# A change to a kernel

A Trainium2 kernel in raw Bass. Each change is traced through the code before it is run; then its result is given, and at the end why.

## The inputs

From the reference program:

~~~python
kernel_name = 'mk_gnn_resnorm_d4_gnn_r16_6ef9b5'
~~~

The reference program's inputs, by name, type and shape:

~~~text
x: float32 [3125, 512]
src: int32 [50000]
dst: int32 [50000]
edge_attr_4: float32 [50000, 4]
edge_weight: float32 [50000]
L0_gnn_W: float32 [512, 512]
L0_gnn_W_edge: float32 [4, 512]
L0_gnn_att_src: float32 [4, 128]
L0_gnn_att_dst: float32 [4, 128]
L0_gnn_att_edge: float32 [4, 128]
L0_gnn_bias: float32 [512]
L0_gnn_gamma: float32 [512]
L0_gnn_beta: float32 [512]
L1_gnn_W1: float32 [512, 256]
L1_gnn_b1: float32 [256]
L1_gnn_W2: float32 [256, 512]
L1_gnn_b2: float32 [512]
L2_gnn_W_self: float32 [512, 512]
L2_gnn_b_self: float32 [512]
L2_gnn_W_neigh: float32 [512, 512]
L2_gnn_b_neigh: float32 [512]
L3_gnn_weight: float32 [512, 512]
L3_gnn_bias: float32 [512]
~~~

## The kernel

This version passes the check below. Parts that the changes do not touch are left out, as marked.

~~~python
from contextlib import ExitStack
import concourse.bass as bass
from concourse import mybir
FP = mybir.dt.float32
I32 = mybir.dt.int32
BF = mybir.dt.bfloat16
ALU = mybir.AluOpType
ACT = mybir.ActivationFunctionType
AX = mybir.AxisListType
P = 128
N_NODES, F, HEADS, N_EDGES, HID = 3125, 512, 4, 50000, 256
C = F // HEADS
NT = -(-N_NODES // P)
NODES_PAD = NT * P
LAST_ROWS = N_NODES - (NT - 1) * P
BT = 8
G = 4
EC = -(-N_EDGES // (P * G)) * G
GROUPS = EC // G
EDGES_PAD = P * EC
NB = NT + 1
HOT_COLS, CNT_COLS, ROW_GROUPS, LOW_ROWS = 28, 14, 7, 98
ROW_EDGES = ROW_GROUPS * G * P
assert EC % HOT_COLS == 0 and EC % LOW_ROWS == 0 and EC % CNT_COLS == 0 and GROUPS % ROW_GROUPS == 0
PAIRS_USED = -(-N_EDGES // P) + NT
TILES = -(-PAIRS_USED // (4 * BT)) * 4 * BT
TILES_PAD = TILES + 3 * BT
SLOTS = P * EC
UNUSED = SLOTS + EDGES_PAD - N_EDGES
SPAN = 512
ROWS_T = SLOTS // SPAN
# ... lines 32 to 34 left out
REC, REC_SRC = 8, 4
R_LOCAL, R_OTHER, R_W, R_DST, R_EA = 0, 1, 2, 3, 4
R_HEAD, R_ROW = 1, 3
LAG = 4
T_NODES, T_NEED, T_PLACE, T_DONE = 0, 32, 64, 96
NEG_SLOPE, EPS_BN, EPS_LN, EPS_DEN, EPS_NORM = 0.2, 1e-5, 1e-5, 1e-16, 1e-12
MASKED = -1e30
BIG = 1e30
# ... lines 43 to 48 stand in the diff
    def __init__(self, eng, sem, base=0):
        self.eng, self.sem, self.base, self.n = eng, sem, base, 0
    def run(self, instruction):
        instruction.then_inc(self.sem, 1)
        self.n += 1
        self.eng.wait_ge(self.sem, self.base + self.n)
def in_turn(eng, *stages, peel=0):
# ... lines 56 to 69 left out
def edge_steps(eng, begin, step):
    begin()
    with eng.Fori(0, TILES // BT // 4) as i:
        for q in range(4):
            for n in range(BT):
                step(i * 4 + q, q, n)
def later(g, q, n, by):
    return g + (n + by) // BT, (q + (n + by) // BT) % 4, (n + by) % BT
def uses4(t, q, each):
# ... lines 79 to 87 stand in the diff
    for to, value in zip(held, values):
        eng.reg_alu(to, value, 1, op=ALU.max)
    return held
def node_tiles(nc, engine, table, j):
    return registers(nc, engine, table, T_NODES, j, 0, NT)
class Scope:
    def __init__(self, nc, name):
        self.nc, self.name, self.ctx, self.sems = nc, name, ExitStack(), []
    def __enter__(self):
        return self
    def __exit__(self, *exc):
        if self.sems and exc[0] is None:
# ... lines 100 to 102 left out
    def sb(self, name, shape, dt=FP):
        return self.ctx.enter_context(self.nc.sbuf_tensor(f"{self.name}_{name}", shape, dt))
    def ps(self, name, shape):
        return self.ctx.enter_context(self.nc.psum_tensor(f"{self.name}_{name}", shape, FP))
    def sem(self, name):
        self.sems.append(self.nc.alloc_semaphore(f"{self.name}_{name}"))
        return self.sems[-1]
# ... lines 110 to 114 left out
        sem = self.sems[self.used % n]
# ... lines 116 to 121 left out
        for i, sem in enumerate(self.sems[:self.used]):
            eng.wait_ge(sem, (self.used - i + n - 1) // n * 16)
def scatter_by_src(nc, s, first, groups, records, slots, table):
    row, rec = s.sb("sc_row", [P, 2, SC_EACH], I32), s.sb("sc_rec", [P, 2, SC_EACH, REC_SRC])
    landed = [s.sem(f"sc_landed{h}") for h in range(2)]
    staged, issued = s.sem("sc_staged"), s.sem("sc_issued")
    def program(pool):
        def group(g, h, again):
            at = g * SC_EACH + (first + h) * SC_EACH
# ... lines 131 to 158 left out
        records, edge_logit = s.sb("records", [P, EC, REC]), s.sb("edge_logit", [P, EC, HEADS])
# ... lines 160 to 168 left out
        made, own, own_p, blank_made = (s.sem(n) for n in ("made", "own", "own_p", "blank_made"))
# ... lines 170 to 186 left out
        turned_rows, turned, hot_copied, had_ready, had_high, had_low = (
            s.sem(n) for n in ("turned_rows", "turned", "hot_copied", "had_ready", "had_high", "had_low"))
# ... lines 189 to 192 left out
        projected, evicted, stored = s.sem("projected"), s.sem("evicted"), [s.sem(f"stored{q}") for q in range(2)]
# ... lines 194 to 206 left out
            keep, pads_at = one.sb("keep", [P, 1]), one.sb("pads_at", [P, 1])
# ... lines 208 to 349 left out
                    def copy(step, to):
                        act.wait_ge(x_turned, step + 1)
                        act.copy(to, (p_had, p_h)[step % 2][:, :].rearrange("p (i n) -> p i n", i=F // P)).then_inc(x_copied, 1)
# ... lines 353 to 494 left out
            rows = two.sb("rows", [P, 2, 2, ROW_EDGES], BF)
# ... lines 496 to 627 left out
                    def evict(t):
                        act.wait_ge(projected, t + 1)
                        if t >= 2:
                            act.wait_ge(stored[t % 2], t // 2 * 16)
                        act.copy(h[:, t % 2, :], p_h[:, :]).then_inc(evicted, 1)
# ... lines 633 to 715 left out
        last = dve.tensor_scalar(sel[:, i, :], need, base[0:rows, i:i + 1], None, ALU.is_equal)
    return last
class PairTable:
    def __init__(self, k, s, w, key, table, banks, marks, need, place):
        self.k, self.w, self.here, self.table = k, w, slice(key, key + 1), table
        self.banks, self.marks, self.need, self.place = banks, marks, need, place
        self.marked, self.summed, self.needed, self.told, self.placing = (
            s.sem("pt_" + n) for n in ("marked", "summed", "needed", "told", "placing"))
    def mark(self, dve):
        at, pair = self.k.columns[0:NT, :], self.w.pair
        upto, some, less, late = (pair[:, i, self.here] for i in range(4))
        dve.tensor_scalar(self.marks[0][:, 0:TILES], at[:, 0:TILES], upto, None, ALU.is_ge)
        dve.tensor_scalar(self.marks[1][:, 0:TILES], at[:, 0:TILES], upto, less, ALU.is_ge, ALU.mult)
        dve.tensor_scalar(self.marks[2][:, 0:EC], at[:, 0:EC], late, some, ALU.is_ge, ALU.mult).then_inc(self.marked, 1)
    def sums(self, pe):
        pe.wait_ge(self.marked, 1)
        for i, width, first in ((1, TILES, 1), (0, TILES, None), (2, EC, 2 * BT + 1 - LAG)):
            last = pe.matmul(self.banks[i][:, 0:width], self.k.ones[0:NT, :], self.marks[i][:, 0:width],
                             start=True, stop=first is None)
            if first is not None:
# ... lines 736 to 748 stand in the diff
        dve.wait_ge(self.needed, 1)
        dve.tensor_scalar(self.place, self.need[T_PLACE:T_PLACE + 1, :], float(BT - 1), None, ALU.add).then_inc(self.placing, 1)
        dve.wait_ge(self.placing, 1)
        return dve.tensor_scalar(self.table[T_PLACE:T_PLACE + 1, 0:TILES], self.place, BT - 1, None, ALU.bitwise_and)
def attention_weights(nc, k, w, by_dst, node_rows, rec, att, acc, dst_table, background):
    R, LAST = ROWS_T, SPAN - 1
    with Scope(nc, "mx") as s:
        zt, nt = s.sb("zt", [R, SPAN, REC]), s.sb("nt", [R, SPAN, REC])
# ... lines 757 to 759 left out
        ends, whole, frac = s.sb("ends", [NT, 2]), s.sb("whole", [NT, 3, 2], I32), s.sb("frac", [NT, 2], I32)
        whole_f, frac_f, some = s.sb("whole_f", [NT, 3, 2]), s.sb("frac_f", [NT, 2]), s.sb("some", [NT, 2])
        number = s.sb("number", [NT, 2])
        passed, minus = s.sb("passed", [NT, TILES]), s.sb("minus", [NT, P])
        base, sel = s.sb("base", [P, SPAN // P]), s.sb("sel", [R, SPAN // P, TILES])
# ... lines 765 to 770 left out
        low, high = top, s.sb("high", [R, HEADS, SPAN])
# ... lines 772 to 775 left out
        p_t = [s.ps(f"p_t{i}", [P, F]) for i in range(4)]
# ... lines 777 to 780 left out
        above_ready, below_ready, exped, turned, evicted = (s.sem(n) for n in (
            "above_ready", "below_ready", "exped", "turned", "evicted"))
        evicted_act, evicted_dve = s.sem("evicted_act"), s.sem("evicted_dve")
        constant = s.sem("constant")
# ... lines 785 to 791 stand in the diff
        with nc.Block() as block:
            @block.sync
            def _(sp):
                sp.dma_start(nt[:, :, :].rearrange("p r f -> p (r f)"),
                             node_rows[0:SLOTS, :].rearrange("(p r) f -> p (r f)", p=R)).then_inc(nodes_loaded, 16)
                sp.dma_start(zt[:, :, :].rearrange("p r f -> p (r f)"),
# ... lines 798 to 804 stand in the diff
            def _(pe):
                def channel(c):
                    if c < 2:
                        return zt[:, :, (R_OTHER, R_W)[c]]
                    if c < EARLY:
                        return above[:, c - SEEN, :]
                    return high[:, max(c - EARLY - 1, 0), :]
                def free(c):
                    if c >= 4:
                        if c - 4 < EARLY:
                            pe.wait_ge(evicted_act, c - 3)
                        else:
                            pe.wait_ge(evicted_dve, c - 3 - EARLY)
                def turn(c):
# ... lines 819 to 821 left out
                    last.then_inc(turned, 1)
                def spread(c, channel, counts):
                    free(c)
                    for i in range(SPAN // P):
                        last = pe.matmul(p_t[c % 4][:, 0:TILES], channel[:, i * P:(i + 1) * P], sel[:, i, :],
                                         start=(i == 0), stop=(i == SPAN // P - 1 and not counts))
                    if counts:
                        last = pe.matmul(p_t[c % 4][:, 0:TILES], minus[:, :], passed[:, :], start=False, stop=True)
                    last.then_inc(turned, 1)
# ... lines 831 to 834 left out
                pe.matmul(p_edge[0:R, 0:1], k.shift[0:R, 0:R], zt[:, LAST, R_DST:R_DST + 1],
                          start=True, stop=True).then_inc(before_row, 1)
                for c in range(2):
                    turn(c)
                pe.wait_ge(flagged, 1)
# ... lines 840 to 845 stand in the diff
                pe.transpose(p_ends[0:HEADS, 2 * R:3 * R], behind[:, :, 0], k.ident[0:R, 0:R])
                pe.transpose(p_ends[0:HEADS, 3 * R:4 * R], kept_b[:, 0:1].broadcast_to([R, HEADS]), k.ident[0:R, 0:R]).then_inc(
                    ends_turned, 1)
                pe.wait_ge(carried, 1)
                pe.transpose(p_carry[0:R, 0:2 * HEADS], carry_f[:, 0:R], k.ident[0:2 * HEADS, 0:2 * HEADS])
                pe.transpose(p_carry[0:R, 2 * HEADS:3 * HEADS], carry_b[:, 1:R + 1], k.ident[0:HEADS, 0:HEADS]).then_inc(
# ... lines 852 to 861 left out
            def tiles(to, c):
                return (to[:, :, c].rearrange("p (r i) -> p i r", i=SPAN // P))
            def turned_rows(c):
                return p_t[c % 4][:, 0:SPAN // P * R].rearrange("p (i r) -> p i r", i=SPAN // P)
            @block.scalar
            def _(act):
                def evict(c, to, at):
                    act.wait_ge(turned, c + 1)
# ... lines 870 to 879 stand in the diff
                act.copy(ends_f[:, :], p_ends[0:2 * HEADS, 0:2 * R])
                act.copy(ends_b[:, :], p_ends[0:HEADS, 2 * R:4 * R]).then_inc(ends_copied, 1)
                act.wait_ge(carry_turned, 1)
                act.copy(carry[:, :], p_carry[0:R, 0:3 * HEADS]).then_inc(carry_copied, 1)
                for c in range(SEEN, EARLY):
                    evict(c, own_att, HEADS + 1 + c - SEEN).then_inc(evicted_act, 1)
                for h in range(HEADS):
                    act.wait_ge(below_ready, h + 1)
                    act.activation(high[:, h, :], low[:, h, :], ACT.Exp).then_inc(exped, 1)
            @block.vector
            def _(dve):
                c = Chain(dve, own)
                dve.scalar_tensor_tensor(up[:, :], k.columns[:, 0:P], 1.0, k.pf[:, :], ALU.add, ALU.is_equal).then_inc(constant, 1)
# ... lines 893 to 969 left out
def attention_sums(nc, k, rec, att, pairs, h_table, acc, h_all):
    RING, HOTS, HALVES = 4, 4, EC // BT
    U, WIDE = 2 * BT, F - C + ATT
    with Scope(nc, "at") as s:
        rows = s.sb("rows", [P, BT, F + ATT])
        index = s.sb("index", [P, 2, BT], I32)
        hot, hot_first = s.sb("hot", [P, 2 * HOTS, P]), s.sb("hot_first", [P, 2 * HOTS, P])
        part = [s.ps(f"part{i}", [P, 2 * F]) for i in range(RING)]
        gathered = [s.sem(f"gathered{n}") for n in range(BT)]
        granted, indexed, freed = s.sem("granted"), s.sem("indexed"), s.sem("freed")
        hot_ready, first_ready = s.sem("hot_ready"), s.sem("first_ready")
        weighed, summed, added = (s.sem(n) for n in ("weighed", "summed", "added"))
        held = s.sem("held")
        other = rec[:, :, R_ROW].bitcast(I32)
        def halves(eng, half):
            with eng.Fori(0, HALVES // 2) as i:
                for h in range(2):
                    half(i * 2, h, True)
            half(HALVES - 1, 0, False)
        with nc.Block() as block:
            @block.sync
            def _(sp):
                for i in range(5):
                    sp.dma_start(h_all[:, i * 5:(i + 1) * 5, :],
                                 h_table.rearrange("(t p) f -> p t f", p=P)[:, i * 5:(i + 1) * 5, :]).then_inc(held, 16)
                sp.wait_ge(held, 80)
            @block.gpsimd
            def _(pool):
                def half(g, h, more):
                    pool.wait_ge(indexed, g + (h + 1))
                    for n in range(BT):
                        pool.wait_ge(freed, g * BT + (h * BT + n + 1))
                        pool.sem_inc(granted, 1)
                        pool.indirect_dma_start(
                            rows[:, n, 0:F], None, h_table,
                            bass.IndirectOffsetOnAxis(index[:, h, n:n + 1], 0)).then_inc(gathered[n], 16)
                halves(pool, half)
# ... lines 1007 to 1009 left out
                def stage(g, h):
                    act.copy(index[:, h % 2, :], col(other, g * BT + h * BT, BT)).then_inc(indexed, 1)
# ... lines 1012 to 1059 left out
                def mark(j, n):
                    dve.tensor_tensor(hot[:, n:n + HOTS, :], k.columns[:, 0:P].unsqueeze(1).broadcast_to([P, HOTS, P]),
                                      rec[:, bass.ds(j, HOTS), R_LOCAL].unsqueeze(2).broadcast_to([P, HOTS, P]),
                                      ALU.is_equal).then_inc(hot_ready, 1)
# ... lines 1064 to 1086 left out
def batch_norm(nc, k, w, inp, acc, h_all, background):
    with Scope(nc, "bn") as s:
# ... lines 1089 to 1094 left out
        loaded, own, ready, summed, centred = (s.sem(n) for n in ("loaded", "own", "ready", "summed", "centred"))
        squared, added, rooted, asked = s.sem("squared"), s.sem("added"), s.sem("rooted"), s.sem("asked")
        under, exped, weighed, own_scaled = (s.sem(n) for n in ("under", "exped", "weighed", "own_scaled"))
        GROUP = 5
        with nc.Block() as block:
            @block.sync
            def _(sp):
                sp.dma_start(gamma[:, :], inp["gamma"].partition_broadcast(P)).then_inc(loaded, 16)
            block.gpsimd(background(s))
            @block.tensor
            def _(pe):
                for t in range(NT):
                    pe.wait_ge(ready, t // GROUP + 1)
                    last = pe.matmul(p_sum[:, :], (k.ones if t < NT - 1 else k.last_rows)[:, :],
                                     acc[:, t, 0:F], start=(t == 0), stop=(t == NT - 1))
                last.then_inc(summed, 1)
                for t in range(NT):
                    pe.wait_ge(squared, t + 1)
                    pe.matmul(p_var[:, :], (k.ones if t < NT - 1 else k.last_rows)[:, :],
                              square[:, t % 2, :], start=(t == 0), stop=(t == NT - 1)).then_inc(added, 1)
# ... lines 1115 to 1135 left out
            def _(dve):
# ... lines 1137 to 1167 left out
                for g in range(0, NT, GROUP):
                    here = acc[:, g:g + GROUP, 0:F]
# ... lines 1170 to 1175 left out
class Records:
    def __init__(self, k, s, source, rec, pairs, banks, sel):
        self.k, self.source, self.rec, self.pairs = k, source, rec, pairs
        self.zt = s.sb("zt", [ROWS_T, SPAN, REC_SRC])
        self.numbers, self.minus = s.sb("numbers", [T_NEED + 1, TILES_PAD]), s.sb("minus", [1, P])
        self.base, self.sel = s.sb("base", [P, SPAN // P]), sel
        self.p_need, self.p_row, self.p_weight, self.p_local = banks
        self.loaded, self.told, self.spread, self.chosen, self.turned, self.filled, self.rowed, self.copied = (s.sem(n) for n in (
            "loaded", "told", "spread", "chosen", "turned", "filled", "rowed", "copied"))
    def load(self, sp):
        sp.dma_start(self.zt[:, :, :].rearrange("p r f -> p (r f)"),
                     self.source[0:SLOTS, :].rearrange("(p r) f -> p (r f)", p=ROWS_T)).then_inc(self.loaded, 16)
    def fill(self, pool):
        pool.memset(self.rec[:, TILES:TILES_PAD, R_LOCAL], -1.0).then_inc(self.filled, 1)
    def choose(self, dve):
# ... lines 1191 to 1193 left out
        for row in (T_NODES, T_NEED):
# ... lines 1195 to 1197 left out
        dve.wait_ge(self.spread, 1)
        selection(dve, self.k, self.sel, self.base, self.p_need[0:ROWS_T, 0:TILES], ROWS_T).then_inc(self.chosen, 1)
    def turn(self, pe):
        numbers, ident = self.numbers, self.k.ident[0:ROWS_T, 0:ROWS_T]
        pe.wait_ge(self.told, 1)
# ... lines 1203 to 1213 stand in the diff
        pe.matmul(self.p_local[:, 0:TILES], self.minus[:, :], numbers[T_NODES:T_NODES + 1, 0:TILES],
                  start=False, stop=True).then_inc(self.turned, 1)
    def tiles(self, bank):
        return bank[:, 0:SPAN // P * ROWS_T].rearrange("p (i r) -> p i r", i=SPAN // P)
    def rows(self, act):
        act.wait_ge(self.turned, 1)
        act.copy(self.rec[:, 0:EC, R_ROW].bitcast(I32).rearrange("p (r i) -> p i r", i=SPAN // P),
                 self.tiles(self.p_row)).then_inc(self.rowed, 1)
# ... lines 1222 to 1254 stand in the diff
                if records is not None:
# ... lines 1256 to 1349 stand in the diff
    p_t = [s.ps(f"p_t{i}", [P, kt * P]) for i in range(2)]
    constant = s.sem("constant")
    loaded = [s.sem(f"loaded{q}") for q in range(4)]
    stored = [s.sem(f"stored{q}") for q in range(4)]
    prepared, turned, copied, multiplied = (s.sem(n) for n in ("prepared", "turned", "copied", "multiplied"))
    finished = s.sem("finished")
    parts = range(len(finish))
    done = [finished if polish is None else s.sem(f"done{i}") for i in parts]
# ... lines 1358 to 1364 left out
    def output_free(eng, t, q):
        eng.wait_ge(stored[q], uses4(t, q, 16 * n_stores))
    with nc.Block() as block:
# ... lines 1368 to 1387 left out
        def _(dve):
            if constants:
                dve.wait_ge(constant, 16 * len(constants))
            def part(i):
# ... lines 1392 to 1443 left out
            def copy(t, q):
                act.wait_ge(turned, t + 5)
                act.wait_ge(multiplied, t + 1)
                act.copy(s.a_t[:, q % 2, :], p_t[q % 2][:, :]).then_inc(copied, 1)
# ... lines 1448 to 1463 left out
        self.k, self.weight, self.source, self.made, self.offset = k, weight, source, made, offset
        self.a_t = s.sb("fu_a_t", [P, 2, F])
        self.p_t = [s.ps(f"fu_p_t{i}", [P, F]) for i in range(2)]
        self.banks = [s.ps(f"fu_bank{i}", [P, width]) for i in range(2)]
        self.turned, self.copied, self.multiplied, self.used = (
            s.sem("fu_" + n) for n in ("turned", "copied", "multiplied", "used"))
    def begin(self, pe):
        for sem, n in ((self.turned, 4), (self.used, 4), (self.copied, 2), (self.multiplied, 2)):
# ... lines 1472 to 1481 left out
    def copy(self, act, t, q):
        act.wait_ge(self.turned, t + 5)
        act.wait_ge(self.multiplied, t + 1)
        act.copy(self.a_t[:, q % 2, :], self.p_t[q % 2][:, :]).then_inc(self.copied, 1)
# ... lines 1486 to 1500 left out
        self.passed = s.sem("ln_passed")
# ... lines 1502 to 1516 left out
def gat_output(nc, k, w, inp, x0, x1, table, acc, src_table, background):
    with Scope(nc, "n1") as s:
# ... lines 1519 to 1525 left out
        own, own_f, biased, added, rooted, normed, applied, made = (
            s.sem(n) for n in ("own", "own_f", "biased", "added", "rooted", "normed", "applied", "made"))
        product = FollowUp(k, s, HID, w1, lambda i, q: scaled[:, q, i * P:(i + 1) * P], made, 0)
        marks, need = s.sb("marks", [NT, 3, TILES]), s.sb("need", [ROWS_T, TILES])
        pairs = PairTable(k, s, w, 1, src_table, [s.ps(f"p_tab{i}", [P, F]) for i in range(3)],
                          [marks[:, i, :] for i in range(3)], need[:, :], s.sb("place", [P, TILES], I32)[T_PLACE:T_PLACE + 1, :])
        with nc.Block() as block:
# ... lines 1533 to 1555 left out
            def _(pe):
                product.begin(pe)
                pairs.sums(pe)
                pe.wait_ge(constant, 32)
                in_turn(pe, (lambda t, q: product.turn(pe, t, q), -2), (lambda t, q: product.multiply(pe, t, q), -3))
# ... lines 1561 to 1582 left out
            def _(act):
# ... lines 1584 to 1590 left out
                def scale(t, q):
# ... lines 1592 to 1599 left out
def gcn_hidden(nc, w, b1, table, acc, background):
    with Scope(nc, "n2") as s:
        hid = s.sb("hid", [P, 4, HID])
        biased, scaled, stored = (s.sem(n) for n in ("biased", "scaled", "stored"))
        with nc.Block() as block:
            @block.sync
            def _(sp):
                def store(t, q):
                    sp.wait_ge(scaled, t + 1)
                    sp.dma_start(rows_of(table, t), acc[:, bass.ds(t, 1), 0:HID]).then_inc(stored, 16)
                in_turn(sp, (store, 0))
                sp.wait_ge(stored, NT * 16)
            block.gpsimd(background(s))
            @block.vector
            def _(dve):
                def bias(t, q):
                    dve.scalar_tensor_tensor(hid[:, q, :].unsqueeze(1), acc[:, bass.ds(t, 1), 0:HID], col(w.dinv, t),
                                             b1[:, :].unsqueeze(1), ALU.mult, ALU.add).then_inc(biased, 1)
                def relu(t, q):
                    dve.wait_ge(biased, t + 1)
                    dve.tensor_scalar(acc[:, bass.ds(t, 1), 0:HID], hid[:, q, :].unsqueeze(1), 0.0, col(w.dinv, t),
                                      ALU.max, ALU.mult).then_inc(scaled, 1)
                in_turn(dve, (bias, 1), (relu, 0))
def gcn_output(nc, k, w, w2, b2, w_self, b_self, x1, x2, self_part, acc, background):
    with Scope(nc, "n3") as s:
# ... lines 1625 to 1641 stand in the diff
            c.run(norm.moments(dve, c, here, q))
            mean = norm.mv[:, q, 0:1]
            return dve.scalar_tensor_tensor(ms[:, q:q + 1], mean, mean, norm.mv[:, q, 1:2], ALU.mult, ALU.add)
        def take(dve, t, q, product):
            here = self_part[:, bass.ds(t, 1), :]
            dve.tensor_tensor(here, product.unsqueeze(1), b_self[:, :].unsqueeze(1), ALU.add).then_inc(biased, 1)
            dve.wait_ge(biased, t + 1)
# ... lines 1649 to 1651 left out
        def add(dve, c, t, q):
            here = y[:, q, :]
# ... lines 1654 to 1664 left out
def sage_output(nc, k, w, w_neigh, b, w3, b3, self_part, support, acc, background):
    with Scope(nc, "n4") as s:
# ... lines 1667 to 1669 left out
        banks = [s.ps(f"bank{i}", [P, F]) for i in range(2)]
        def prepare(act, t, q):
            return act.activation(a[:, q, :].unsqueeze(1), acc[:, bass.ds(t, 1), 0:F], ACT.Copy,
                                  scale=col(w.rdeg, t))
        def finish(dve, c, t, q):
            here = y[:, q, :]
# ... lines 1676 to 1691 left out
        own, own_f, added, rooted, normed, applied = (
            s.sem(n) for n in ("own", "own_f", "added", "rooted", "normed", "applied"))
# ... lines 1694 to 1696 left out
            def _(sp):
                sp.sem_inc(applied, 4)
                for q in range(4):
                    sp.sem_inc(stored[q], 16)
                def store(t, q):
                    rows = P if not isinstance(t, int) or t < NT - 1 else LAST_ROWS
                    sp.wait_ge(applied, t + 5)
                    sp.dma_start(result[bass.ds(t * P, rows), :], out[0:rows, q, :]).then_inc(stored[q], 16)
                in_turn(sp, (store, -1))
                for q in range(4):
                    sp.wait_ge(stored[q], (1 + (NT + 3 - q) // 4) * 16)
            @block.vector
            def _(dve):
                def add(t, q):
                    c = Chain(dve, own, t * (1 + norm.MOMENTS))
                    dve.wait_ge(applied, t + 1)
                    c.run(dve.tensor_tensor(y[:, q, :].unsqueeze(1), acc[:, bass.ds(t, 1), 0:F], kept[:, bass.ds(t, 1), :], ALU.add))
                    norm.moments(dve, c, y[:, q, :], q).then_inc(added, 1)
                def factors(t, q):
                    dve.wait_ge(rooted, t + 1)
                    norm.factors(dve, Chain(dve, own_f, t * norm.FACTORS), t, q).then_inc(normed, 1)
                in_turn(dve, (add, 0), (factors, -1))
            @block.scalar
            def _(act):
                def root(t, q):
                    act.wait_ge(added, t + 1)
                    norm.root(act, q).then_inc(rooted, 1)
                def apply(t, q):
                    act.wait_ge(normed, t + 1)
                    act.wait_ge(stored[q], uses4(t, q, 16))
                    norm.apply(act, y[:, q, :], out[:, q, :], q).then_inc(applied, 1)
                in_turn(act, (root, 0), (apply, -1))
def build(nc, inp, result):
# ... lines 1730 to 1733 left out
    by_dst, by_src = dram("edges_by_dst", [UNUSED, REC]), dram("edges_by_src", [UNUSED, REC_SRC])
# ... lines 1735 to 1738 left out
    x1, x2, support = (dram(n, [NODES_PAD, F]) for n in ("x1", "x2", "support"))
    with Scope(nc, "k") as held:
        k, w = Held(), Held()
        k.ident, k.before = held.sb("ident", [P, P]), held.sb("before", [P, P])
        k.ident_b, k.shift, k.pf = held.sb("ident_b", [P, P], BF), held.sb("shift", [P, P]), held.sb("pf", [P, P])
        k.ones, k.last_rows = held.sb("ones", [P, P]), held.sb("last_rows", [P, P])
        k.columns = held.sb("columns", [P, TILES_PAD])
        k.eps_ln, k.eps_bn = held.sb("eps_ln", [P, 1]), held.sb("eps_bn", [P, 1])
        w.node_logit = held.sb("node_logit", [P, NT * 2 * HEADS])
# ... lines 1748 to 1754 stand in the diff
        front(nc, k, w, inp, h_table, by_dst, node_rows, by_src, low_rows, src_records, src_slots)
        rec = held.sb("rec", [P, TILES_PAD, REC_SRC])
        acc = held.sb("acc", [P, NT + 1, ACCW])
        shares = (8, 10, 14, 2, 30, 34)
# ... lines 1759 to 1778 left out
        with Scope(nc, "wc") as wc:
# ... lines 1780 to 1784 left out
            b_neigh, load_b_neigh = bias(wc, "b_neigh", F)
            w3, load_w3 = weight(wc, "w3", "W3", F, F)
            b3, load_b3 = bias(wc, "b3", F)
            self_part = wc.sb("self_part", [P, NT, F])
# ... lines 1789 to 1799 stand in the diff
           L2_gnn_W_self, L2_gnn_b_self, L2_gnn_W_neigh, L2_gnn_b_neigh, L3_gnn_weight, L3_gnn_bias):
    import numpy as np
    import concourse.bacc as bacc
    from concourse.bass_utils import run_bass_kernel_spmd
# ... lines 1804 to 1811 left out
def laid_out(np, a):
# ... lines 1813 to 1823 left out
    def rows(name):
        return np.ascontiguousarray(np.asarray(a[name]))
    def turned(name):
# ... lines 1827 to 1837 left out
~~~

## The check

Each version is built for the chip and then run in the instruction-level simulator with its race detector on. The run must end, and the outputs must be finite and agree with the reference within bounds. A version can fail by a data race, a semaphore race, a deadlock, NaN or inf, wrong values, a read of memory that it has not written, or a refusal by the build. The simulator fills memory that was never written with NaN and refuses most reads of bytes that still belong to an earlier tile.

## Change 1, to the kernel above

~~~diff
--- before.py
+++ after.py
@@ -43,6 +43,7 @@
 ACCW = F + 12
 DEN, DEG, ABOVE = F, F + HEADS, F + HEADS + 1
 ATT = 2 * HEADS + 1
+BANKS, T_ENDS = 4, TILES_PAD
 SC_EACH = 4
 TINY = 1e-30
 class Chain:
@@ -79,9 +80,9 @@
     return (t - q) * (each // 4) + each
 def col(ap, j, n=1):
     return ap[:, bass.ds(j, n)]
-def registers(nc, engine, table, row, j, low, high):
+def registers(nc, engine, table, row, j, low, high, n=BT):
     _, values = nc.values_load_multi_w_load_instructions(
-        table[row:row + 1, bass.ds(j, BT)], engines=[engine], min_val=low, max_val=high,
+        table[row:row + 1, bass.ds(j, n)], engines=[engine], min_val=low, max_val=high,
         skip_runtime_bounds_check_because="the numbers are clamped, or counts of tiles and pairs")
     return values
 def at_least_one(eng, held, values):
@@ -736,13 +737,16 @@
                 last = pe.matmul(self.banks[i][:, 0:width], self.k.ones[0:1, :], self.k.columns[0:1, first:first + width],
                                  start=False, stop=True)
             last.then_inc(self.summed, 1)
+        pe.matmul(self.banks[2][0:1, EC:EC + NT], self.w.pair[:, 0, self.here], self.k.ident[0:NT, 0:NT],
+                  start=True, stop=True, skip_group_check=True).then_inc(self.summed, 1)
     def needs(self, dve):
         dve.wait_ge(self.summed, 1)
         dve.tensor_scalar(self.need, self.banks[1][0:ROWS_T, 0:TILES], float(EC), None, ALU.min).then_inc(self.needed, 1)
     def rows(self, act):
         act.wait_ge(self.needed, 1)
         act.copy(self.table[T_NEED:T_NEED + 1, 0:TILES], self.need[T_NEED:T_NEED + 1, :])
-        act.wait_ge(self.summed, 3)
+        act.wait_ge(self.summed, 4)
+        act.copy(self.table[0:1, T_ENDS:T_ENDS + NT], self.banks[2][0:1, EC:EC + NT])
         act.copy(self.table[T_NODES:T_NODES + 1, 0:TILES], self.banks[0][T_NODES:T_NODES + 1, 0:TILES])
         act.copy(self.table[T_DONE:T_DONE + 1, 0:EC], self.banks[2][T_DONE:T_DONE + 1, 0:EC]).then_inc(self.told, 1)
     def places(self, dve):
@@ -785,7 +789,7 @@
         numbered, ranked, chosen = (s.sem(n) for n in ("numbered", "ranked", "chosen"))
         pairs = PairTable(k, s, w, 0, dst_table, (p_tab, p_ends, p_carry), (passed, high[0:NT, 0, :], high[0:NT, 1, :]),
                           most[:, 0, 0:TILES], most[T_PLACE:T_PLACE + 1, 1, 0:TILES].bitcast(I32))
-        SEEN = 3
+        SEEN = 4
         EARLY = SEEN + HEADS
         own_att = att[:, 1:1 + EC, :]
         scatters = background(s)
@@ -798,7 +802,7 @@
                              by_dst[0:SLOTS, :].rearrange("(p r) f -> p (r f)", p=R)).then_inc(loaded, 16)
             @block.gpsimd
             def _(pool):
-                pool.memset(rec[:, TILES:TILES_PAD, R_HEAD], 0.0)
+                pool.memset(rec[:, TILES:TILES_PAD, R_HEAD:R_W + 1], 0.0)
                 pool.memset(rec[:, TILES:TILES_PAD, R_LOCAL], -1.0).then_inc(filled, 1)
                 scatters(pool)
             @block.tensor
@@ -840,6 +844,7 @@
                 pe.matmul(p_edge[0:R, 8:9], up[0:R, 0:R], same[:, 0:1], start=True, stop=True).then_inc(next_row, 1)
                 pe.wait_ge(chosen, 1)
                 spread(2, zt[:, :, R_LOCAL], True)
+                spread(3, zt[:, :, R_W], False)
                 pe.wait_ge(scanned, 1)
                 pe.transpose(p_ends[0:2 * HEADS, 0:R], ahead[:, :, LAST], k.ident[0:R, 0:R])
                 pe.transpose(p_ends[0:2 * HEADS, R:2 * R], kept_f[:, LAST:SPAN].broadcast_to([R, 2 * HEADS]), k.ident[0:R, 0:R])
@@ -870,10 +875,11 @@
                     return act.copy(tiles(to, at), turned_rows(c))
                 pairs.rows(act)
                 evict(0, rec[:, 0:EC, :].bitcast(I32), R_ROW).then_inc(evicted_act, 1)
-                evict(1, own_att, HEADS)
-                act.copy(tiles(rec[:, 0:EC, :], R_W), turned_rows(1)).then_inc(evicted_act, 1)
+                evict(1, own_att, HEADS).then_inc(evicted_act, 1)
                 act.wait_ge(turned, 3)
                 act.copy(rec[:, 0:TILES, R_LOCAL], p_t[2][:, 0:TILES]).then_inc(evicted_act, 1)
+                act.wait_ge(turned, 4)
+                act.copy(rec[:, 0:TILES, R_W], p_t[3][:, 0:TILES]).then_inc(evicted_act, 1)
                 act.activation(acc[:, :, :], k.ones[:, 0:1].unsqueeze(2).broadcast_to([P, NT + 1, ACCW]), ACT.Copy,
                                scale=0.0).then_inc(filled, 1)
                 act.wait_ge(ends_turned, 1)
@@ -1203,11 +1209,14 @@
         pe.matmul(self.p_need[:, 0:TILES], self.k.ones[T_NEED:T_NEED + 1, :], numbers[T_NEED:T_NEED + 1, 0:TILES],
                   start=True, stop=True).then_inc(self.spread, 1)
         pe.wait_ge(self.loaded, 16)
-        for field, bank in ((R_OTHER, self.p_row), (R_W, self.p_weight)):
-            for i in range(SPAN // P):
-                last = pe.transpose(bank[:, i * ROWS_T:(i + 1) * ROWS_T], self.zt[:, i * P:(i + 1) * P, field], ident)
-            last.then_inc(self.turned, 1)
+        for i in range(SPAN // P):
+            last = pe.transpose(self.p_row[:, i * ROWS_T:(i + 1) * ROWS_T], self.zt[:, i * P:(i + 1) * P, R_OTHER], ident)
+        last.then_inc(self.turned, 1)
         pe.wait_ge(self.chosen, 1)
+        for i in range(SPAN // P):
+            last = pe.matmul(self.p_weight[:, 0:TILES], self.zt[:, i * P:(i + 1) * P, R_W], self.sel[:, i, :],
+                             start=(i == 0), stop=(i == SPAN // P - 1))
+        last.then_inc(self.turned, 1)
         for i in range(SPAN // P):
             pe.matmul(self.p_local[:, 0:TILES], self.zt[:, i * P:(i + 1) * P, R_LOCAL], self.sel[:, i, :],
                       start=(i == 0), stop=False)
@@ -1222,33 +1231,31 @@
         act.wait_ge(self.rowed, 1)
     def others(self, act):
         act.wait_ge(self.turned, 2)
-        act.copy(self.rec[:, 0:EC, R_W].rearrange("p (r i) -> p i r", i=SPAN // P), self.tiles(self.p_weight))
+        act.copy(self.rec[:, 0:TILES, R_W], self.p_weight[:, 0:TILES])
         act.wait_ge(self.turned, 3)
         act.copy(self.rec[:, 0:TILES, R_LOCAL], self.p_local[:, 0:TILES]).then_inc(self.copied, 1)
         act.wait_ge(self.copied, 1)
     def known(self, dve):
         dve.wait_ge(self.filled, 1)
         dve.wait_ge(self.copied, 1)
-def aggregate(nc, k, name, rec, pairs, table, width, acc, fetch=(), source=None):
-    RING, HOTS, HALVES = 8, 4, EC // BT
+def aggregate(nc, k, name, rec, pairs, table, width, acc, fetch=(), source=None, keep=True):
+    RING = 16 if source is None else 8
     with Scope(nc, name) as s:
         rows = s.sb("rows", [P, BT, width])
-        index = s.sb("index", [P, 2, BT], I32)
-        hot = s.sb("hot", [P, 2 * HOTS, P])
-        part = [s.ps(f"part{i}", [P, F]) for i in range(RING)]
+        hot = s.sb("hot", [P, RING, P])
+        blank = s.sb("blank", [1, F])
+        part = s.ctx.enter_context(nc.psum_tensor(f"{name}_part", [P, BANKS, F], FP))
         gathered = [s.sem(f"gathered{n}") for n in range(BT)]
-        indexed, granted, freed = s.sem("indexed"), s.sem("granted"), s.sem("freed")
-        weighed, hot_ready = s.sem("weighed"), s.sem("hot_ready")
-        summed, added, cleared = s.sem("summed"), s.sem("added"), s.sem("cleared")
-        records = None if source is None else Records(k, s, source, rec, pairs, part[0:4],
-                                                      rows[0:ROWS_T, BT - LAG:BT, 0:TILES])
-        other = rec[:, :, R_ROW].bitcast(I32)
+        arrived, freed = s.sem("arrived"), s.sem("freed")
+        hot_ready, summed = s.sem("hot_ready"), s.sem("summed")
+        blank_made, blanked, opened, begun, evicted = (
+            s.sem(n) for n in ("blank_made", "blanked", "opened", "begun", "evicted"))
         fetched = s.sem("fetched")
-        def halves(eng, half):
-            with eng.Fori(0, HALVES // 2) as i:
-                for h in range(2):
-                    half(i * 2, h, True)
-            half(HALVES - 1, 0, False)
+        records = None
+        if source is not None:
+            banks = [s.ps(f"pt{i}", [P, F]) for i in range(4)]
+            records = Records(k, s, source, rec, pairs, banks, rows[0:ROWS_T, BT - LAG:BT, 0:TILES])
+        other = rec[:, :, :].bitcast(I32)
         with nc.Block() as block:
             @block.sync
             def _(sp):
@@ -1256,94 +1263,94 @@
                     records.load(sp)
                 for to, of in fetch:
                     sp.dma_start(to, of).then_inc(fetched, 16)
+                held = [sp.alloc_register(f"{s.name}_done{n}") for n in range(BT)]
+                sp.sem_inc(freed, BT - LAG)
+                for e in range(EC):
+                    n = e % BT
+                    if n == 0:
+                        done = at_least_one(sp, held, registers(nc, mybir.EngineType.SP, pairs, T_DONE, e, 1,
+                                                                TILES + 2 * BT))
+                    sp.wait_ge(gathered[n], (e // BT + 1) * 16)
+                    sp.sem_inc(arrived, 1)
+                    sp.wait_ge(summed, done[n])
+                    sp.sem_inc(freed, 1)
                 if fetch:
                     sp.wait_ge(fetched, 16 * len(fetch))
+            @block.gpsimd
+            def _(pool):
+                if records is not None:
+                    records.fill(pool)
+                    pool.wait_ge(records.rowed, 1)
+                for e in range(EC):
+                    pool.wait_ge(freed, e + 1)
+                    pool.indirect_dma_start(rows[:, e % BT, :], None, table,
+                                            bass.IndirectOffsetOnAxis(other[:, e, R_ROW:R_ROW + 1], 0)).then_inc(gathered[e % BT], 16)
             @block.scalar
             def _(act):
-                held = [act.alloc_register(f"{s.name}_done{n}") for n in range(BT)]
-                def stage(g, h):
-                    act.copy(index[:, h % 2, :], col(other, g * BT + h * BT, BT)).then_inc(indexed, 1)
-                def half(g, h, more):
-                    done = at_least_one(act, held, registers(nc, mybir.EngineType.Activation, pairs, T_DONE,
-                                                             g * BT + h * BT, 1, TILES + 2 * BT))
-                    for n in range(BT):
-                        if n == 2 and more:
-                            stage(g, h + 1)
-                        act.wait_ge(gathered[n], g * 16 + (h + 1) * 16)
-                        act.wait_ge(summed, done[n])
-                        act.sem_inc(freed, 1)
-                        act.activation(rows[:, n, :], rows[:, n, :], ACT.Copy,
-                                       scale=col(rec[:, :, R_W], g * BT + (h * BT + n))).then_inc(weighed, 1)
-                act.sem_inc(freed, BT - LAG)
+                zero = k.ones[:, 0:1].broadcast_to([P, width])
+                def open_bank(t):
+                    if keep:
+                        act.copy(part[:, t % BANKS, 0:width], acc[:, t, 0:width]).then_inc(opened, 1)
+                    else:
+                        act.activation(part[:, t % BANKS, 0:width], zero, ACT.Copy, scale=0.0).then_inc(opened, 1)
                 if records is not None:
                     records.rows(act)
-                stage(0, 0)
-                if records is not None:
                     records.others(act)
-                halves(act, half)
-            @block.gpsimd
-            def _(pool):
-                def half(g, h, more):
-                    pool.wait_ge(indexed, g + (h + 1))
-                    for n in range(BT):
-                        pool.wait_ge(freed, g * BT + (h * BT + n + 1))
-                        pool.sem_inc(granted, 1)
-                        pool.indirect_dma_start(
-                            rows[:, n, :], None, table,
-                            bass.IndirectOffsetOnAxis(index[:, h, n:n + 1], 0)).then_inc(gathered[n], 16)
-                if records is not None:
-                    records.fill(pool)
-                halves(pool, half)
+                act.wait_ge(blanked, 1)
+                for t in range(BANKS):
+                    open_bank(t)
+                for t in range(NT):
+                    n = t % BT
+                    if n == 0:
+                        ends = registers(nc, mybir.EngineType.Activation, pairs, 0, T_ENDS + t, 0, TILES, min(BT, NT - t))
+                    if t == 0:
+                        act.wait_ge(begun, 1)
+                    act.wait_ge(summed, ends[n] + 2 * BT)
+                    act.copy(acc[:, t, 0:width], part[:, t % BANKS, 0:width]).then_inc(evicted, 1)
+                    if t + BANKS < NT:
+                        act.wait_ge(evicted, t + 1)
+                        open_bank(t + BANKS)
+                act.sem_inc(opened, 1)
             @block.vector
             def _(dve):
-                def mark(j, n):
-                    dve.tensor_tensor(hot[:, n:n + HOTS, :], k.columns[:, 0:P].unsqueeze(1).broadcast_to([P, HOTS, P]),
-                                      rec[:, bass.ds(j, HOTS), R_LOCAL].unsqueeze(2).broadcast_to([P, HOTS, P]),
-                                      ALU.is_equal).then_inc(hot_ready, 1)
+                dve.memset(blank[:, :], 0.0).then_inc(blank_made, 1)
                 if records is not None:
                     records.choose(dve)
-                    dve.memset(acc[:, :, 0:width], 0.0).then_inc(cleared, 1)
-                    dve.wait_ge(cleared, 1)
                     records.known(dve)
-                mark(0, 0)
-                with dve.Fori(0, TILES // BT // 2) as i:
-                    g = i * 2
-                    for h in range(2):
-                        tile = node_tiles(nc, mybir.EngineType.DVE, pairs, g * BT + h * BT)
-                        for n in range(BT):
-                            u = h * BT + n
-                            if n % HOTS == 0:
-                                dve.wait_ge(summed, g * BT + (u + 2 * BT))
-                                mark(g * BT + (u + HOTS), (n + HOTS) % (2 * HOTS))
-                            if n % 2 == 0:
-                                dve.wait_ge(summed, g * BT + (u + 2 * BT + 2))
-                            dve.wait_ge(added, g * BT + (u + RING))
-                            here = acc[:, bass.ds(tile[n], 1), 0:width]
-                            dve.tensor_tensor(here, here, part[u % RING][:, 0:width].unsqueeze(1),
-                                              ALU.add).then_inc(added, 1)
+                for j in range(TILES):
+                    if j >= RING and j % 4 == 0:
+                        dve.wait_ge(summed, 2 * BT + j - RING + 4)
+                    dve.tensor_scalar(hot[:, j % RING, :], k.columns[:, 0:P], rec[:, j, R_LOCAL:R_LOCAL + 1],
+                                      rec[:, j, R_W:R_W + 1], ALU.is_equal, ALU.mult).then_inc(hot_ready, 1)
             @block.tensor
             def _(pe):
                 if records is not None:
                     records.turn(pe)
+                pe.wait_ge(blank_made, 1)
+                for b in range(BANKS):
+                    last = pe.matmul(part[:, b, :], k.ones[0:1, :], blank[:, :], start=True, stop=True, skip_group_check=True)
+                last.then_inc(blanked, 1)
+                pe.wait_ge(opened, BANKS)
                 pe.sem_inc(summed, 2 * BT)
-                pe.sem_inc(added, RING)
+                pe.sem_inc(begun, 1)
                 held = [pe.alloc_register(f"{s.name}_need{n}") for n in range(BT // 2)]
                 with pe.Fori(0, TILES // BT // 2) as i:
                     g = i * 2
                     for h in range(2):
-                        place = registers(nc, mybir.EngineType.PE, pairs, T_PLACE, g * BT + h * BT, 0, BT - 1)
-                        need = at_least_one(pe, held, registers(nc, mybir.EngineType.PE, pairs, T_NEED,
-                                                                g * BT + h * BT, 1, EC)[1::2])
+                        at = g * BT + h * BT
+                        place = registers(nc, mybir.EngineType.PE, pairs, T_PLACE, at, 0, BT - 1)
+                        need = at_least_one(pe, held, registers(nc, mybir.EngineType.PE, pairs, T_NEED, at, 1, EC)[1::2])
+                        tile = node_tiles(nc, mybir.EngineType.PE, pairs, at)
                         for n in range(BT):
                             u = h * BT + n
-                            if n % HOTS == 0:
-                                pe.wait_ge(hot_ready, g * 2 + (u // HOTS + 1))
+                            if n % 4 == 0:
+                                pe.wait_ge(hot_ready, g * BT + (u + 4))
                             if n % 2 == 0:
-                                pe.wait_ge(weighed, need[n // 2])
-                                pe.wait_ge(added, g * BT + (u + 2))
-                            pe.matmul(part[u % RING][:, 0:width], hot[:, u % (2 * HOTS), :],
+                                pe.wait_ge(arrived, need[n // 2])
+                            pe.wait_ge(opened, tile[n] + 1)
+                            pe.matmul(part[:, bass.ds(tile[n] % BANKS, 1), 0:width].rearrange("p o f -> p (o f)"), hot[:, u % RING, :],
                                       rows[:, bass.ds(place[n], 1), :].rearrange("p o f -> p (o f)"),
-                                      start=True, stop=True).then_inc(summed, 1)
+                                      start=False, stop=True, skip_group_check=True).then_inc(summed, 1)
 def node_pass(nc, k, s, kt, constants, weights, banks, loads, read_in, stores, operand, prepare,
               finish, roots=(), polish=None, background=None, follow_up=None, store_taken=False):
     s.a_t = s.sb("a_t", [P, 2, kt * P])
@@ -1625,17 +1632,13 @@
         a = s.sb("a", [P, 4, HID])
         x = s.sb("x", [P, 4, F])
         y, out = s.sb("y", [P, 4, F]), s.sb("out", [P, 4, F])
-        biased, taken, passed = s.sem("biased"), s.sem("taken"), s.sem("passed")
+        biased = s.sem("biased")
         ms, length, rlen = s.sb("ms", [P, 4]), s.sb("length", [P, 4]), s.sb("rlen", [P, 1])
         norm = Norm(k, s)
         banks = [s.ps(f"bank{i}", [P, F]) for i in range(2)]
         def prepare(act, t, q):
-            act.activation(a[:, q, :].unsqueeze(1), acc[:, bass.ds(t, 1), 0:HID], ACT.Copy,
-                           scale=col(w.dinv, t)).then_inc(taken, 1)
-            act.wait_ge(taken, t + 1)
-            act.sem_inc(passed, 1)
-            return act.activation(acc[:, bass.ds(t, 1), 0:F], k.ones[:, 0:1].unsqueeze(2).broadcast_to([P, 1, F]), ACT.Copy,
-                                  scale=0.0)
+            return act.activation(a[:, q, :].unsqueeze(1), acc[:, bass.ds(t, 1), 0:HID], ACT.Copy,
+                                  scale=col(w.dinv, t))
         def product(dve, c, t, q):
             here = y[:, q, :]
             c.run(dve.tensor_tensor(here, banks[q % 2][:, :], b2[:, :], ALU.add))
@@ -1748,7 +1751,7 @@
         w.node_rec, w.node_row = held.sb("node_rec", [P, NT, REC]), held.sb("node_row", [P, NT], I32)
         w.bn_scale = held.sb("bn_scale", [P, F])
         w.dinv, w.rdeg = held.sb("dinv", [P, NT]), held.sb("rdeg", [P, NT])
-        dst_pairs, src_pairs = (held.sb(n, [P, TILES_PAD], I32) for n in ("dst_pairs", "src_pairs"))
+        dst_pairs, src_pairs = (held.sb(n, [P, TILES_PAD + NT], I32) for n in ("dst_pairs", "src_pairs"))
         w.counts, w.starts = held.sb("counts", [NT, 2]), held.sb("starts", [NT, 2])
         w.pair = held.sb("pair", [NT, 4, 2])
         src_records, src_slots = held.sb("src_records", [P, EC, REC_SRC]), held.sb("src_slots", [P, EC], I32)
@@ -1789,11 +1792,11 @@
             aggregate(nc, k, "g2", rec, dst_pairs, scaled_hid, HID, acc,
                       fetch=[load_w2, load_b2, load_w_self, load_b_self, load_w_neigh, load_b_neigh, load_w3, load_b3])
             gcn_output(nc, k, w, w2, b2, w_self, b_self, x1, x2, self_part, acc, behind[4])
-            aggregate(nc, k, "g3", rec, dst_pairs, x2, F, acc)
+            aggregate(nc, k, "g3", rec, dst_pairs, x2, F, acc, keep=False)
             sage_output(nc, k, w, w_neigh, b_neigh, w3, b3, self_part, support, acc, behind[5])
             with Scope(nc, "rs") as rs:
                 rec_src = rs.sb("rec_src", [P, TILES_PAD, REC_SRC])
-                aggregate(nc, k, "g4", rec_src, src_pairs, support, F, acc, source=by_src)
+                aggregate(nc, k, "g4", rec_src, src_pairs, support, F, acc, source=by_src, keep=False)
             conv_output(nc, k, self_part, result, acc)
 def kernel(x, src, dst, edge_attr_4, edge_weight, L0_gnn_W, L0_gnn_W_edge, L0_gnn_att_src, L0_gnn_att_dst,
            L0_gnn_att_edge, L0_gnn_bias, L0_gnn_gamma, L0_gnn_beta, L1_gnn_W1, L1_gnn_b1, L1_gnn_W2, L1_gnn_b2,
~~~

### Trace

1. Hunks, in order.
- `BANKS, T_ENDS = 4, TILES_PAD`; `registers` gains a count `n`.
- `PairTable.sums`: new matmul into `banks[2][0:1, EC:EC+NT]`; `rows` waits `summed` 4 and copies it to `table[0:1, T_ENDS:]`.
- `SEEN` 3 to 4; the pad memset covers fields 1:3; `spread(3, R_W)` into `p_t[3]`, evicted to `rec[:, 0:TILES, R_W]`.
- `Records.turn`/`others`: R_W is spread through `sel` into `p_weight`.
- `aggregate`: accumulation in `part [P,4,F]` PSUM; SP takes over `freed`, adds `arrived`; Pool indexes from `rec`; ACT opens and evicts banks; DVE builds weighted `hot` with RING 16 or 8; new semaphores `blank_made`, `blanked`, `opened`, `begun`, `evicted`.
- `gcn_output` no longer zeroes `acc`; pair tables widen by NT; g3 and g4 get `keep=False`.

2. Constants. NT=25, EC=ceil(50000/512)*4=392, PAIRS_USED=391+25=416, TILES=416, TILES_PAD=440, ROWS_T=98. EC/BT=49; the PE loop makes 26 trips of 16 matmuls.

3. Ends matmul. Columns 392:417 fit a 512-column bank, provided `p_carry` is that wide; its shape is left out. Operands `[25,1]` and `[25,25]` give `[1,25]`. The Trainium skill, "PSUM — Partial Sum Buffer", states that a first matmul clears the written-bits, not the data, so columns 0:392 keep their sums. ACT reads after `summed` 4. The table row 0 columns 440:465 lie inside 465.

4. `SEEN`=4, EARLY=8. `turned` counts c=0,1,2,3; `evicted_act` counts evict 0, evict 1, R_LOCAL, R_W, so `free(4)` waits 1 and `free(7)` waits 4, each for bank c%4. `spread(3)` calls `free(3)`, which waits for nothing, and `p_t[3]` has no earlier printed writer. The uses of `EARLY` in lines 852 to 861 and 893 to 969 are left out. Does anything still read `rec[:, 0:EC, R_W]` by edge column? `attention_sums` lines 1012 to 1059 are left out.

5. Space in PSUM. Without a source: 4 banks. With a source: `part` 4 plus `pt0..3` 4, exactly 8 banks, and `Records` allocates only SBUF. SBUF: `hot` grows from 4096 to 8192 bytes for g2 and g3, `blank` adds 2048, tables add 200, `index` frees 64. The total cannot be formed.

6. `hot` ring, RING=16. DVE j=16 waits `summed >= 16+0+4=20`, meaning matmuls 0..3 are done; it writes slots 0..3. j=412 waits 416, matmuls up to 399, slots 12..15 last read by 396..399. PE at u=0 waits `hot_ready` 4, last trip 400+12+4=416=TILES. The PE reads `u % 16`, and g*BT is a multiple of 16. With RING=8, j=8 waits 20 and PE matmuls 0..3 need only `hot_ready` 4; slot `u % 8` equals j%8. No cycle arises.

7. Gather ring. SP gives `freed` 4, so Pool starts e=0..3. SP at e waits `gathered`, raises `arrived`, waits `summed >= done[n]`, raises `freed` to 5+e. This is the old ACT order with `weighed` replaced by `arrived`; the old `weighed` for e came after the `done[n]` wait, the new `arrived` before it, so PE waits are met no later. Gather e+4 still follows the same `done` wait. In g4 slots 4..7 alias `sel`: gather 4 needs `done[0] >= 1`, met at the earliest by `pe.sem_inc(summed, 2*BT)`. That sequencer increment follows `pe.wait_ge(opened, BANKS)`, and ACT raises `opened` only after `records.others` waited `turned` 3, so `sel` is read out first.

8. Pool reads `other[:, e, R_ROW:R_ROW+1]`. In g4 it waits `rowed`; ACT later writes fields R_W and R_LOCAL, other bytes of `rec`. `records.fill` writes columns 416:440, which DVE no longer reads (j<416).

9. Removed `granted`. Old Pool did `wait_ge(freed)`, `sem_inc(granted)`, then the DMA. Now `freed` is raised by `sp.sem_inc` directly after SP's own waits, and Pool's wait precedes the DMA issue. Each `gathered[n]` has one DMA in flight: gather e+8 needs `freed` e+9, raised at SP step e+4, after SP waited on gather e. The wait for `(e//8+1)*16` can be met only by gather e.

10. Written-bits. The blank matmul is K=1, M=128, `start=True` over all 512 columns, so all bits of the four banks are set. ACT writes leave the bits alone per the same PSUM page, so each `start=False` matmul adds onto the seed, `acc` tile t or zero. No later matmul clears a `part` bank. ACT writes fp32 to PSUM, a legal 4-byte write, after `blanked`.

11. Bank hand-over. Matmul with tile T waits `opened >= T+1`; open T+4 follows evict T through `evicted`. Evict t waits `summed >= ends[t]+16`. `mark` computes `is_ge(column, upto)` and sum 0 counts those over nodes tiles, so the tile of pair j is the number of t with upto[t] <= j; pairs of tile t are j < upto[t]. `ends` is `pair[:,0]`, which is upto, so the wait covers exactly those matmuls. ACT touches bank t%4 while PE works on tiles above t, up to t+3, all other banks. `opened` reaches 4+21=25, then 26.

12. Padding pairs. For j >= upto[24] the tile is 25: bank 1, wait `opened >= 26`. That count comes from `act.sem_inc(opened, 1)` after evict 24. Bank 1 last held tile 21, evicted with `.then_inc(evicted)`, but t=21 fails `t + BANKS < NT`, so no `wait_ge(evicted, 22)` exists; t=21..24 have none. Is the read of bank 1 by evict 21 complete when the padding matmul writes it? The PSUM page warns that a sequencer instruction waits only for dispatch of earlier instructions, not completion. So `sem_inc(opened)` carries no completion of copy 21. The last real increments of `opened`, opens 21..24 at t=17..20, precede copy 21. No semaphore chain runs from copy 21 to PE. Also the `sem_inc` can land before open 24 completes only if ACT's waits pass early; evict 24 needs tile 24 summed, hence `opened` 25 first, so the count is sound.

13. Do padding pairs exist? 50000 edges fill 391 columns; each of 24 tile boundaries adds at most one pair, giving at most 415 < 416, unless slot layout pads per tile; lines 32 to 34 and the pair computation are left out. `node_tiles` allows NT and `acc` has NT+1 tiles, which fits at least one pair with tile 25. Copy 21 is three copies earlier and in time long finished, since copies 22..24 each sit behind `summed` waits, but those waits order nothing about copy 21's completion.

14. `keep`. g2 seeds from `acc`, written by `gcn_hidden`; g3 and g4 seed zero, matching the removed zeroing. `aggregate` no longer writes `acc` tile 25. The `begun` wait precedes the first `summed` wait on ACT; DVE waits of 20 and above need PE increments after the base 16.

15. Weighing. Counts, bits, space in PSUM and values close on the printed lines. The open point is step 12: a PE write to `part` bank 1 against ACT's read for tile 21, linked only by a sequencer increment. Whether the detector credits `sem_inc` with earlier ACT work, the Trainium skill does not say; the explicit `evicted` waits elsewhere show such completion being carried by waits. Semaphore complaints on SP's register waits rank below. The forecast is a data race on bank 1 in g2, with a pass as the next most likely outcome.

Verdict before the run: it fails with a data race (chance of passing: 38 in 100).

### Result

The version failed with a data race.

~~~text
PsumBankConflict: PSUM bank conflict (core 0): PE WRITE(g1_part) and the earlier Activation READ(g1_part) both use PSUM bank 1, partitions 0-31, and nothing orders them: the earlier instruction is Activation instruction #1924 and engine PE is only synchronized with Activation instructions through #1923.
Prior Instruction I-19896 : ACT TensorCopy wait:S[g1_summed]>=R[Activation_tmp_19893] out=[dt.float32@k_acc_set+11004:[[13624, 128], [1, 256]]] in=[dt.float32@g1_part_set+512:[[2048, 128], [1, 256]]]  update:S[g1_evicted]++1
Current Instruction I-20900 :  PE Matmult out=[dt.float32@g1_part_set:R[PE_tmp_20898][[2048, 128], [1, 256]]] in=[dt.float32@g1_rows_set:R[PE_tmp_20890][[2048, 128], [1, 256]], dt.float32@g1_hot_set+1920:[[2048, 128], [1, 128]]] start_tensor_calc=False stop_tensor_calc=True tile_size=(128, 128) tile_position=(0, 0)  update:S[g1_summed]++1
~~~

## Trying a fix

Step 12 of the trace found this: `acc` offset 11004 is 21 * 524, so Activation #1924 is evict 21, reading bank 1. PE is ordered only through #1923. Slot 1920 / 128 = 15 fits padding pair 415. The final `opened` increment must follow a wait for every eviction.

~~~diff
--- before.py
+++ after.py
@@ -1311,4 +1311,5 @@
                         act.wait_ge(evicted, t + 1)
                         open_bank(t + BANKS)
+                act.wait_ge(evicted, NT)
                 act.sem_inc(opened, 1)
             @block.vector
~~~

The 25 evictions raise `evicted` to exactly NT, so the wait can end and count 26 of `opened` then carries the completed read of tile 21 to PE. No eviction waits for a padding pair, so no cycle forms. One patched line serves every call of `aggregate`. The remaining risk is a second fault in a later call, chiefly g4 with its `Records` path, or wrong values from left-out lines. A pass is more likely than not. Chance of passing: 77 in 100.

The patched version ran through, but was refused by a rule of the check.

~~~text
loaded_wait: it waits on a semaphore against a value that is loaded from memory and that nothing bounds; a chip waits for ever on a negative one: load it with value_load(min_val=, max_val=), which asserts them, or wait against max(value, 0): ['Activation_tmp_19733', 'Activation_tmp_19739', 'Activation_tmp_19745', 'Activation_tmp_19751', 'Activation_tmp_19757', 'Activation_tmp_19763', 'Activation_tmp_19769', 'Activation_tmp_19775', 'Activa
~~~

### A second try, on top of the first

The first race is gone; a second fault that it hid now shows. The message is cut inside its list, and every name shown belongs to Activation. `registers` passes bounds but also `skip_runtime_bounds_check_because`, so nothing asserts them. The changed line `act.wait_ge(summed, ends[n] + 2 * BT)` waits against such a loaded value plus 16, while other loaded counts pass through `at_least_one` first. `pe.wait_ge(opened, tile[n] + 1)` makes the same slip, and is likely in the cut part. The repair tried here bounds the finished sum from below at each wait. Correct sums are at least 16 for `ends` and 1 for `tile`, so a maximum with 1 alters neither count. A separate register for the maximum follows the form of `at_least_one`.

~~~diff
--- before.py
+++ after.py
@@ -90,4 +90,8 @@
         eng.reg_alu(to, value, 1, op=ALU.max)
     return held
+def bounded_sum(eng, held, value, by):
+    eng.reg_alu(held[0], value, by, op=ALU.add)
+    eng.reg_alu(held[1], held[0], 1, op=ALU.max)
+    return held[1]
 def node_tiles(nc, engine, table, j):
     return registers(nc, engine, table, T_NODES, j, 0, NT)
@@ -1289,4 +1293,5 @@
             def _(act):
                 zero = k.ones[:, 0:1].broadcast_to([P, width])
+                until = [act.alloc_register(f"{s.name}_until{n}") for n in range(2)]
                 def open_bank(t):
                     if keep:
@@ -1306,5 +1311,5 @@
                     if t == 0:
                         act.wait_ge(begun, 1)
-                    act.wait_ge(summed, ends[n] + 2 * BT)
+                    act.wait_ge(summed, bounded_sum(act, until, ends[n], 2 * BT))
                     act.copy(acc[:, t, 0:width], part[:, t % BANKS, 0:width]).then_inc(evicted, 1)
                     if t + BANKS < NT:
@@ -1333,4 +1338,5 @@
                 last.then_inc(blanked, 1)
                 pe.wait_ge(opened, BANKS)
+                open_to = [pe.alloc_register(f"{s.name}_open{n}") for n in range(2)]
                 pe.sem_inc(summed, 2 * BT)
                 pe.sem_inc(begun, 1)
@@ -1349,5 +1355,5 @@
                             if n % 2 == 0:
                                 pe.wait_ge(arrived, need[n // 2])
-                            pe.wait_ge(opened, tile[n] + 1)
+                            pe.wait_ge(opened, bounded_sum(pe, open_to, tile[n], 1))
                             pe.matmul(part[:, bass.ds(tile[n] % BANKS, 1), 0:width].rearrange("p o f -> p (o f)"), hot[:, u % RING, :],
                                       rows[:, bass.ds(place[n], 1), :].rearrange("p o f -> p (o f)"),
~~~

Both new waits now read a register whose last operation is a maximum with 1, which is the remedy the message asks for. The counts stay as they were, and the patched version already ran through with them, so no race or wrong value should return. The new risks are the two added registers on each engine, and `reg_alu` with a plain register as its source, a form that no printed line shows. A pass is likely. Chance of passing: 82 in 100.

The patched version passed the check.

The run confirms both repairs in the simulator; the patched version was not run on a chip. `evicted` now orders copy 21 before the padding matmul, which cures the race. It orders more than the race needs, and the first try's "must follow a wait for every eviction" is too strict: count 22 covers bank 1, while NT also awaits copies 22 to 24. The maxima bound the waits and leave correct counts alone. With correct tables every sum is already at least 1, so this part of the patch changes no wait and only meets the rule of the check. That the PE wait was also refused was a guess at unseen text; no run tested that edit alone.

## Why change 1 failed

The deciding rule comes from the Trainium skill, "PSUM — Partial Sum Buffer": a sequencer instruction waits for earlier instructions to be dispatched, not completed, so its increment is no completion signal. Before the change, in the loop over the pairs, each read of a `part` bank was DVE's `tensor_tensor`, which raised `added` itself, and PE waited on `added` before it wrote the ring again.

The second fault has its own rule: a wait against a value loaded from memory needs an asserted range or a maximum, because a chip waits for ever on a negative one.

That page says a PE write against a ScalarE read of one bank and quadrant at the same time raises a collision error, mostly with wrong read data. In the failing version no semaphore excludes this on a chip, but PE runs the matmuls of tiles 22 to 24 after those of tile 21 and before the padding matmul, so an actual overlap is unsettled (not run).

The trace in hindsight. The result settles step 13 (a matmul does write bank 1 after evict 21) and step 15's doubt (the detector does not credit `sem_inc`). The rule that step 12 takes from the PSUM page already pointed that way.

Step 15, "bank 1 in g2": the message names `g1_part`, an aggregate call in left-out lines. Steps 5 and 14 also leave g1 out; its `hot` slot 15 shows that it has the 16-slot ring too.

Step 15 ranks "SP's register waits" as a risk, but those pass through `at_least_one`. The printed part of the refusal names registers of Activation, and the only wait on a loaded value that the change gives Activation is the one on `ends[n] + 2 * BT`, whose lower bound step 11 did not examine.

Step 13's 415 is 391+24, but it rested on left-out lines, as did steps 3, 4 and 5. Its "long finished" is a guess about timing.

To carry over. When a PSUM bank ring is handed from an evicting engine back to PE, run the tail trips where the reopen branch is skipped, including padding indices that wrap onto a used bank. A closing `sem_inc` carries the completion of the last copy that read the bank only if a wait that covers that copy, or an explicit drain, precedes it; an increment attached to the copy itself, on which PE waits, serves as well. Then check that each wait against a loaded value, and each sum made from one, has a lower bound.
